# A change to a kernel

A Trainium2 kernel in Tile for eight cores. Each change is traced through the code before it is run; then its result is given, and at the end why.

## The reference

~~~python
import numpy as np
import jax
import jax.numpy as jnp
def _softmax(x, axis=-1):
    return jax.nn.softmax(x, axis=axis)
def _gelu(x):
    return jax.nn.gelu(x, approximate=True)
def _silu(x):
    return jax.nn.silu(x)
def _sigmoid(x):
    return jax.nn.sigmoid(x)
def _layernorm(x, axis=-1, eps=1e-05):
    m = jnp.mean(x, axis=axis, keepdims=True)
    v = jnp.var(x, axis=axis, keepdims=True)
    return (x - m) / jnp.sqrt(v + eps)
def _scatter_add(tgt, idx, src, axis=0):
    return tgt.at[idx].add(src)
def _segment_sum(src, seg, n):
    return jax.ops.segment_sum(src, seg, n)
kernel_name = 'mk_seq_preln_d1_jaxref_r8_d3fe8d'
def setup_float32(seed: int=0):
    np.random.seed(seed)
    _w = jnp.asarray
    def _L0_attn_setup():
        import jax, jax.numpy as jnp
        import numpy as np
        H = 8
        LN_EPS = 1e-05
        key = jax.random.key(0)
        ks = jax.random.split(key, 4)
        B, S, D = (4, 256, 128)
        x = jax.random.normal(ks[0], (B, S, D), dtype=jnp.float32)
        sc = 1.0 / np.sqrt(D)
        Wq = jax.random.normal(ks[1], (D, D), dtype=jnp.float32) * sc
        Wk = jax.random.normal(ks[2], (D, D), dtype=jnp.float32) * sc
        Wv = jax.random.normal(ks[3], (D, D * H), dtype=jnp.float32) * sc
        return {'x': x, 'Wq': Wq, 'bq': jnp.zeros((D,), jnp.float32), 'Wk': Wk, 'bk': jnp.zeros((D,), jnp.float32), 'Wv': Wv, 'bv': jnp.zeros((D * H,), jnp.float32), 'gamma': jnp.ones((D,), jnp.float32), 'beta': jnp.zeros((D,), jnp.float32)}
    _L0_attn_in = _L0_attn_setup()
    def _L0_ffn_setup():
        import jax, jax.numpy as jnp
        import numpy as np
        NUM_EXPERTS = 8
        TOP_K = 2
        D_MODEL = 128
        D_HID = 512
        BATCH, SEQ = (2, 256)
        key = jax.random.key(0)
        ks = jax.random.split(key, 5)
        s = 0.02
        return {'x': jax.random.normal(ks[0], (BATCH, SEQ, D_MODEL), dtype=jnp.float32), 'Wg': jax.random.normal(ks[1], (D_MODEL, NUM_EXPERTS), dtype=jnp.float32) * s, 'bg': jnp.zeros((NUM_EXPERTS,), dtype=jnp.float32), 'W0': jax.random.normal(ks[2], (NUM_EXPERTS, D_MODEL, D_HID), dtype=jnp.float32) * s, 'b0': jnp.zeros((NUM_EXPERTS, D_HID), dtype=jnp.float32), 'W1': jax.random.normal(ks[3], (NUM_EXPERTS, D_MODEL, D_HID), dtype=jnp.float32) * s, 'b1': jnp.zeros((NUM_EXPERTS, D_HID), dtype=jnp.float32), 'W2': jax.random.normal(ks[4], (NUM_EXPERTS, D_HID, D_MODEL), dtype=jnp.float32) * s, 'b2': jnp.zeros((NUM_EXPERTS, D_MODEL), dtype=jnp.float32)}
    _L0_ffn_in = _L0_ffn_setup()
    _d = {'L0_attn_x': _L0_attn_in['x'], 'L0_attn_Wq': _L0_attn_in['Wq'], 'L0_attn_bq': _L0_attn_in['bq'], 'L0_attn_Wk': _L0_attn_in['Wk'], 'L0_attn_bk': _L0_attn_in['bk'], 'L0_attn_Wv': _L0_attn_in['Wv'], 'L0_attn_bv': _L0_attn_in['bv'], 'L0_attn_gamma': _L0_attn_in['gamma'], 'L0_attn_beta': _L0_attn_in['beta'], 'L0_ffn_Wg': _L0_ffn_in['Wg'], 'L0_ffn_bg': _L0_ffn_in['bg'], 'L0_ffn_W0': _L0_ffn_in['W0'], 'L0_ffn_b0': _L0_ffn_in['b0'], 'L0_ffn_W1': _L0_ffn_in['W1'], 'L0_ffn_b1': _L0_ffn_in['b1'], 'L0_ffn_W2': _L0_ffn_in['W2'], 'L0_ffn_b2': _L0_ffn_in['b2']}
    _x0 = _d['L0_attn_x']
    _d['L0_attn_x'] = jax.random.normal(jax.random.fold_in(jax.random.key(0), 1), (2, 2048, 128), dtype=_x0.dtype)
    del _x0
    return _d
def reference_float32(L0_attn_x, L0_attn_Wq, L0_attn_bq, L0_attn_Wk, L0_attn_bk, L0_attn_Wv, L0_attn_bv, L0_attn_gamma, L0_attn_beta, L0_ffn_Wg, L0_ffn_bg, L0_ffn_W0, L0_ffn_b0, L0_ffn_W1, L0_ffn_b1, L0_ffn_W2, L0_ffn_b2):
    def _L0_attn_ref(x, Wq, bq, Wk, bk, Wv, bv, gamma, beta):
        import jax, jax.numpy as jnp
        import numpy as np
        H = 8
        LN_EPS = 1e-05
        B, S, D = x.shape
        dk = D // H
        mu = jnp.mean(x, axis=-1, keepdims=True)
        var = jnp.mean(jnp.square(x - mu), axis=-1, keepdims=True)
        xn = (x - mu) * jax.lax.rsqrt(var + LN_EPS) * gamma + beta
        q = (xn @ Wq + bq).reshape(B, S, H, dk).transpose(0, 2, 1, 3)
        k = (xn @ Wk + bk).reshape(B, S, H, dk).transpose(0, 2, 1, 3)
        v = (xn @ Wv + bv).reshape(B, S, H, D).transpose(0, 2, 1, 3)
        scores = jnp.einsum('bhsd,bhtd->bhst', q, k) / jnp.sqrt(jnp.asarray(dk, x.dtype))
        p = jax.nn.softmax(scores, axis=-1)
        att = jnp.einsum('bhst,bhtd->bhsd', p, v)
        out = att.reshape(S, B, D, H).sum(axis=-1).reshape(B, S, D)
        return out
    def _L0_ffn_ref(x, Wg, bg, W0, b0, W1, b1, W2, b2):
        import jax, jax.numpy as jnp
        import numpy as np
        NUM_EXPERTS = 8
        TOP_K = 2
        D_MODEL = 128
        D_HID = 512
        BATCH, SEQ = (2, 256)
        n, s, d = x.shape
        gate_logits = x @ Wg + bg
        top_vals, top_idx = jax.lax.top_k(gate_logits, TOP_K)
        w = jax.nn.softmax(top_vals, axis=-1)
        combine = jnp.sum(jax.nn.one_hot(top_idx, NUM_EXPERTS, dtype=x.dtype) * w[..., None], axis=-2)
        xf = x.reshape(n * s, d)
        h = jnp.einsum('td,edh->eth', xf, W0) + b0[:, None, :]
        g = jax.nn.silu(jnp.einsum('td,edh->eth', xf, W1) + b1[:, None, :])
        y = jnp.einsum('eth,ehd->etd', h * g, W2) + b2[:, None, :]
        out = jnp.einsum('te,etd->td', combine.reshape(n * s, NUM_EXPERTS), y)
        return out.reshape(n, s, d)
    x = L0_attn_x
    x = x + _L0_attn_ref(_layernorm(x, axis=-1), L0_attn_Wq, L0_attn_bq, L0_attn_Wk, L0_attn_bk, L0_attn_Wv, L0_attn_bv, L0_attn_gamma, L0_attn_beta)
    x = x + _L0_ffn_ref(_layernorm(x, axis=-1), L0_ffn_Wg, L0_ffn_bg, L0_ffn_W0, L0_ffn_b0, L0_ffn_W1, L0_ffn_b1, L0_ffn_W2, L0_ffn_b2)
    return x
_drawn_inputs = setup_float32
def setup_float32(seed=0):
    import zlib
    import numpy as np
    out = dict(_drawn_inputs(seed))
    spreads = {'L0_attn_bq': (0.0, 0.1),
     'L0_attn_bk': (0.0, 2.0),
     'L0_attn_bv': (0.0, 0.1),
     'L0_attn_gamma': (1.0, 0.2),
     'L0_attn_beta': (0.0, 0.1),
     'L0_ffn_bg': (0.0, 0.1),
     'L0_ffn_b0': (0.0, 0.8),
     'L0_ffn_b1': (0.0, 0.8),
     'L0_ffn_b2': (0.0, 0.493)}
    factors = {'L0_ffn_W0': 6.904, 'L0_ffn_W1': 6.964, 'L0_ffn_W2': 6.312}
    for name, (base, spread) in spreads.items():
        noise = np.random.default_rng([zlib.crc32(name.encode()), seed]).standard_normal(out[name].shape)
        drawn = base * np.exp(spread * noise) if base else spread * noise
        out[name] = jnp.asarray(drawn.astype(out[name].dtype))
    for name, factor in factors.items():
        out[name] = (out[name] * factor).astype(out[name].dtype)
    return out
def setup_inputs():
    return {k: jnp.asarray(v).astype(jnp.bfloat16) for k, v in setup_float32(0).items()}
def reference(**inputs):
    out = reference_float32(**{k: v.astype(jnp.float32) for k, v in inputs.items()})
    return jax.tree.map(lambda v: v.astype(jnp.bfloat16), out)
~~~

## The kernel

This version passes the check below. Lines that stand in the diff are not repeated here, as marked.

~~~python
import concourse.bass as bass
import concourse.tile as tile
from concourse import mybir
from concourse.masks import make_identity
F32 = mybir.dt.float32
BF16 = mybir.dt.bfloat16
F16 = mybir.dt.float16
U32 = mybir.dt.uint32
AF = mybir.ActivationFunctionType
OP = mybir.AluOpType
AX = mybir.AxisListType
EPS = 1e-5
SHIFT = 7.0
def input_shard_spec():
    hp = ("core_b", "hbm")
    return {
        "L0_attn_x": ("core_a", None, None),
        "L0_attn_Wq": (None, hp),
        "L0_attn_bq": (hp,),
        "L0_attn_Wk": (None, hp),
        "L0_attn_bk": (hp,),
        "L0_attn_Wv": (None, hp),
        "L0_attn_bv": (hp,),
    }
def kernel(tc, ins, outs):
    nc = tc.nc
    x = ins["L0_attn_x"]
    out = outs[0]
    pe, dve, act, pool, sp = nc.tensor, nc.vector, nc.scalar, nc.gpsimd, nc.sync
    import contextlib
    with contextlib.ExitStack() as st:
        cst = st.enter_context(tc.sbuf_pool(name="cst", bufs=1))
        wrk = st.enter_context(tc.sbuf_pool(name="wrk", bufs=2))
        ppool = st.enter_context(tc.sbuf_pool(name="pp", bufs=3))
        psS = st.enter_context(tc.psum_pool(name="psS", bufs=2))
# ... lines 36 to 59 stand in the diff
        w1b = cst.tile([128, 8, 512], BF16, name="w1b")
        w0b = cst.tile([128, 8, 512], BF16, name="w0b")
        W0, W1, W2 = ins["L0_ffn_W0"], ins["L0_ffn_W1"], ins["L0_ffn_W2"]
        wg = cst.tile([128, 8], BF16, name="wg")
        wgb = cst.tile([128, 8], BF16, name="wgb")
        b2 = cst.tile([8, 128], BF16, name="b2")
        sp.dma_start(out=w1s[0:127], in_=W1[:, 0:127, :].rearrange("e d h -> d e h"))
        sp.dma_start(out=w1b[0:127], in_=W1[:, 127:128, :].rearrange("e o h -> o e h").broadcast_to([127, 8, 512]))
        sp.dma_start(out=w0s[0:127], in_=W0[:, 0:127, :].rearrange("e d h -> d e h"))
# ... lines 69 to 167 stand in the diff
            for n in ns:
                dve.bn_stats(stt_[:, n, :], xt[:, n, :])
            for n in ns:
                dve.bn_aggr(mv[:, n, :], stt_[:, n, :])
# ... lines 172 to 247 stand in the diff
            dve.reciprocal(rec[:], pv[:, :, 16])
# ... lines 249 to 255 stand in the diff
            dve.bn_aggr(m2[:], bs[:])
            ve = wrk.tile([128, 1], F32, name="ve")
# ... lines 258 to 274 stand in the diff
            lgs = wrk.tile([128, 8], F32, name="lgs")
            dve.tensor_copy(lgs[:], lg[:])
# ... lines 277 to 312 stand in the diff
                g = psP.tile([128, 512], F32, name="g", tag="g")[:]
                h = psP.tile([128, 512], F32, name="h", tag="h")[:]
# ... lines 315 to 322 stand in the diff
                    hc = wrk.tile([128, 512], BF16, name="hc")
                    act.copy(hc[:], h)
                    dve.tensor_tensor(uu[:], sl[:], hc[:], OP.mult)
                else:
                    dve.tensor_tensor(uu[:], sl[:], h, OP.mult)
            else:
                t = wrk.tile([128, 512], F32, name="t")
                act.activation(t[:], g, AF.Tanh, scale=0.5)
                s = wrk.tile([128, 512], F32, name="s")
                dve.scalar_tensor_tensor(s[:], t[:], 1.0, g, OP.add, OP.mult)
                dve.tensor_tensor(uu[:], s[:], h, OP.mult)
            d[("u", e)] = uu
        def ffn_down(un, e):
            d = ST[un]
            uu = d.pop(("u", e))
            y = psP.tile([128, 128], F32, name="yt", tag="y")
            for j in range(4):
                pe.matmul(y[:], uu[:, j * 128 : j * 128 + 128], w2s[:, e, j, :], start=(j == 0), stop=(j == 3))
            acc = d["x1"]
            if e == 7:
                acc = cst.tile([128, 128], BF16, name=f"res{un}")
                d["res"] = acc
            dve.scalar_tensor_tensor(acc[:], y[:], d["cc"][:, e : e + 1], d["x1"][:], OP.mult, OP.add)
        outr = out[:, :, :].rearrange("b s d -> (b s) d").rearrange("(r h p u) d -> h u p r d", r=8, h=2, u=2)
        def send(un):
            hl, u = un // 2, un % 2
            res = ST[un]["res"]
            ev = cst.tile([128, 8, 128], BF16, name=f"ev{un}")
            with tc.collective(replica_groups=[list(range(8))], shared_outs=[ev[:]], sems=1) as cc:
                (recv,) = cc.sems
# ... lines 353 to 418 stand in the diff
~~~

## The check

Each version is built for the chip and then run in the instruction-level simulator with its race detector on. The run must end, and the outputs must be finite and agree with the reference within bounds. A version can fail by a data race, a semaphore race, a deadlock, NaN or inf, wrong values, a read of memory that it has not written, or a refusal by the build. The simulator fills memory that was never written with NaN and refuses most reads of bytes that still belong to an earlier tile. Tile gives a tile its slot at its first write; tiles of one tag take their slots in the order in which the code first writes them, while other ready work may be reordered; a deadlock over slots is found when the kernel is built.

## Change 1, to the kernel above

~~~diff
--- before.py
+++ after.py
@@ -36,24 +36,29 @@
         psP = st.enter_context(tc.psum_pool(name="psP", bufs=1))
         xt = cst.tile([128, 16, 128], BF16, name="xt")
         xsrc = x[0].rearrange("(p n) d -> p n d", n=16)
-        wqkv = cst.tile([128, 2, 32], BF16, name="wqkv")
+        wr = cst.tile([128, 3, 32], BF16, name="wr")
         wv = cst.tile([128, 256], BF16, name="wv")
         gb = cst.tile([128, 2], BF16, name="gb")
-        brow = cst.tile([1, 32 + 256], BF16, name="brow")
+        bqp = cst.tile([1, 2, 32], BF16, name="bqp")
+        bvr = cst.tile([1, 256], BF16, name="bvr")
         xr = cst.tile([128, 2, 2, 128], BF16, name="xr")
+        dve.memset(wr[:], 0.0)
+        dve.memset(bqp[:], 0.0)
         sp.dma_start(out=xt[:, 0:4, :], in_=xsrc[:, 0:4, :])
-        act.dma_start(out=wqkv[:, 0, :], in_=ins["L0_attn_Wk"][:, :])
-        pool.dma_start(out=gb[:, 0:1], in_=ins["L0_attn_gamma"][:].rearrange("(p o) -> p o", o=1))
-        sp.dma_start(out=wqkv[:, 1, :], in_=ins["L0_attn_Wq"][:, :])
-        pool.dma_start(out=gb[:, 1:2], in_=ins["L0_attn_beta"][:].rearrange("(p o) -> p o", o=1))
-        sp.dma_start(out=brow[:, 0:32], in_=ins["L0_attn_bq"][:].rearrange("(o c) -> o c", o=1))
+        act.dma_start(out=wr[:, 0, :], in_=ins["L0_attn_Wk"][:, :])
+        with nc.allow_non_contiguous_dma("padded heads"):
+            for h in range(2):
+                act.dma_start(out=wr[:, 1 + h, h * 16 : h * 16 + 16], in_=ins["L0_attn_Wq"][:, h * 16 : h * 16 + 16])
+        sp.dma_start(out=gb[:, 0:1], in_=ins["L0_attn_gamma"][:].rearrange("(p o) -> p o", o=1))
         sp.dma_start(out=xt[:, 4:8, :], in_=xsrc[:, 4:8, :])
-        sp.dma_start(out=brow[:, 32:288], in_=ins["L0_attn_bv"][:].rearrange("(o c) -> o c", o=1))
+        sp.dma_start(out=gb[:, 1:2], in_=ins["L0_attn_beta"][:].rearrange("(p o) -> p o", o=1))
+        for h in range(2):
+            sp.dma_start(out=bqp[:, h, h * 16 : h * 16 + 16], in_=ins["L0_attn_bq"][h * 16 : h * 16 + 16].rearrange("(o c) -> o c", o=1))
         sp.dma_start(out=wv[:], in_=ins["L0_attn_Wv"][:, :])
         sp.dma_start(out=xt[:, 8:16, :], in_=xsrc[:, 8:16, :])
+        sp.dma_start(out=bvr[:], in_=ins["L0_attn_bv"][:].rearrange("(o c) -> o c", o=1))
         pid = sp.partition_id()
         xrows = x[0][bass.ds((pid % 4) * 512, 512), :]
-        sp.dma_start(out=xr[:], in_=xrows.rearrange("(h p u) d -> p h u d", h=2, u=2))
         w1s = cst.tile([128, 8, 512], BF16, name="w1s")
         w0s = cst.tile([128, 8, 512], BF16, name="w0s")
         w2s = cst.tile([128, 8, 4, 128], BF16, name="w2s")
@@ -69,99 +74,100 @@
         sp.dma_start(out=w0b[0:127], in_=W0[:, 127:128, :].rearrange("e o h -> o e h").broadcast_to([127, 8, 512]))
         sp.dma_start(out=w1s[127:128, :, :], in_=ins["L0_ffn_b1"][:, :].unsqueeze(0))
         sp.dma_start(out=w0s[127:128, :, :], in_=ins["L0_ffn_b0"][:, :].unsqueeze(0))
+        sp.dma_start(out=xr[:], in_=xrows.rearrange("(h p u) d -> p h u d", h=2, u=2))
         sp.dma_start(out=wg[0:127], in_=ins["L0_ffn_Wg"][0:127, :])
+        dve.memset(wgb[:], 0.0)
+        sp.dma_start(out=wgb[0:127], in_=ins["L0_ffn_Wg"][127:128, :].broadcast_to([127, 8]))
         sp.dma_start(out=wg[127:128], in_=ins["L0_ffn_bg"][:].unsqueeze(0))
         sp.dma_start(out=b2[:], in_=ins["L0_ffn_b2"][:, :])
         sp.dma_start(out=w2s[:], in_=W2[:, :, :].rearrange("e (j p) d -> p e j d", p=128))
+        scr = cst.tile([128, 1], F32, name="scr")
         zz = cst.tile([128, 512], BF16, name="zz")
-        dve.memset(zz[:], 0.0)
-        scr = cst.tile([128, 1], F32, name="scr")
+        idb = cst.tile([128, 128], BF16, name="idb")
+        idf = cst.tile([128, 128], F32, name="idf")
+        amat = cst.tile([128, 128], F32, name="amat")
+        gw = cst.tile([128, 128], F32, name="gw")
+        wvf = cst.tile([128, 32], F32, name="wvf")
+        bvs = cst.tile([1, 32], F32, name="bvs")
+        ones1 = cst.tile([1, 128], F32, name="ones1")
+        oneb = cst.tile([1, 1], BF16, name="oneb")
+        mhalf = cst.tile([128, 8], F32, name="mhalf")
+        ebase = cst.tile([128, 1], F32, name="ebase")
+        vall = cst.tile([128, 16, 2, 17], F16, name="vall")
+        iota = cst.tile([128, 8], F32, name="iota")
+        kT = cst.tile([128, 2048], BF16, name="kT")
+        qT = [cst.tile([128, 2048], BF16, name=f"qT{h}") for h in range(2)]
+        xff = [cst.tile([128, 128], F32, name=f"xff{u}") for u in range(4)]
+        dve.memset(idb[:], 0.0)
+        pool.affine_select(out=idb[:], in_=idb[:], compare_op=OP.not_equal, fill=1.0, base=0, pattern=[[-1, 128]], channel_multiplier=1)
         dve.memset(scr[:], 1.0)
         act.activation(scr[:], scr[:], AF.Sqrt)
-        for _ in range(14):
-            wm = psP.tile([128, 512], F32, name="wm", tag="y")
-            pe.matmul(wm[:], zz[:, 0:128], zz[:], start=True, stop=True)
-        idb = cst.tile([128, 128], BF16, name="idb")
-        idf = cst.tile([128, 128], F32, name="idf")
-        make_identity(nc, idf[:])
-        dve.tensor_copy(idb[:], idf[:])
-        amat = cst.tile([128, 128], F32, name="amat")
-        dve.tensor_scalar(amat[:], idf[:], idf[:, 127:128], None, OP.subtract)
-        wx = cst.tile([128, 416], F32, name="wx")
-        dve.memset(wx[:], 0.0)
-        bmat = cst.tile([128, 128], F32, name="bmat")
-        pool.memset(bmat[:], 0.0)
-        e127 = cst.tile([1, 128], F32, name="e127")
-        pool.memset(e127[:], 0.0)
-        pool.memset(e127[:, 127:128], 1.0)
-        mhalf = cst.tile([128, 8], F32, name="mhalf")
+        dve.memset(zz[:], 0.0)
+        for j in range(6):
+            wm = psP.tile([128, 512], F32, name="wm", tag=("y", "h")[j % 2])
+            for _ in range(2):
+                pe.matmul(wm[:], zz[:, 0:128], zz[:], start=True, stop=True)
+        dve.memset(kT[96:128, :], 1.0)
+        dve.memset(qT[0][96:128, 0:1024], -4.0 * SHIFT / 32.0)
+        dve.tensor_copy(idf[:], idb[:])
+        dve.tensor_scalar(amat[:], idf[:], 1.0 / 128.0, None, OP.subtract)
+        pool.memset(oneb[:], 1.0)
+        pool.memset(ones1[:], 1.0)
         pool.memset(mhalf[:], -0.5)
-        vall = cst.tile([128, 16, 2, 17], F16, name="vall")
-        pool.memset(vall[:], 1.0)
-        iota = cst.tile([128, 8], F32, name="iota")
-        for e in range(8):
-            pool.memset(iota[:, e : e + 1], float(e))
-        xff = [cst.tile([128, 128], F32, name=f"xff{u}") for u in range(4)]
-        for u in range(4):
-            pool.memset(xff[u][:], 1.0)
-        kT = cst.tile([128, 2048], BF16, name="kT")
-        qT = [cst.tile([128, 2048], BF16, name=f"qT{h}") for h in range(2)]
-        pool.memset(kT[96:128, :], 1.0)
-        pool.memset(qT[0][96:128, :], -4.0 * SHIFT / 32.0)
-        pool.memset(qT[1][96:128, :], -4.0 * SHIFT / 32.0)
-        pool.memset(wgb[:], 0.0)
-        wraw = cst.tile([128, 96], F32, name="wraw")
-        gw = cst.tile([128, 96], F32, name="gw")
-        bsum = cst.tile([1, 64], F32, name="bsum")
-        wxh = cst.tile([128, 416], BF16, name="wxh")
-        wxl = cst.tile([128, 416], BF16, name="wxl")
+        pool.memset(ebase[:], 2.718281828459045)
+        pool.memset(vall[:, 0:8], 1.0)
         gbf = cst.tile([128, 2], F32, name="gbf")
-        wps = psP.tile([128, 96], F32, name="wps", tag="pv")
-        def prep_w():
-            dve.tensor_copy(gbf[:], gb[:])
-            dve.tensor_copy(wraw[:, 0:64], wqkv[:].rearrange("p a c -> p (a c)"))
-            dve.tensor_reduce(wraw[:, 64:96], wv[:].rearrange("p (c k) -> p c k", k=8), AX.X, OP.add)
-            dve.tensor_copy(bmat[:, 127:128], gbf[:, 1:2])
-            dve.tensor_scalar(gw[:], wraw[:], gbf[:, 0:1], None, OP.mult)
-            pool.tensor_copy(bsum[:, 0:32], brow[:, 0:32])
-            dve.tensor_reduce(bsum[:, 32:64], brow[:, 32:288].rearrange("p (c k) -> p c k", k=8), AX.X, OP.add)
-            pe.matmul(wps[:], amat[:], gw[:], start=True, stop=False)
-            pe.matmul(wps[:, 32:96], bmat[:], wraw[:, 32:96], start=False, stop=False)
-            pe.matmul(wps[:, 32:96], e127[:], bsum[:], start=False, stop=True)
-            act.copy(wx[:, 0:96].rearrange("p (r c) -> p r c", r=3), wps[:, 0:32].unsqueeze(1).broadcast_to([128, 3, 32]))
-            for h in range(2):
-                o = 128 + h * 128
-                act.copy(
-                    wx[:, o : o + 96].rearrange("p (r c) -> p r c", r=3)[:, :, h * 16 : h * 16 + 16],
-                    wps[:, 32 + h * 16 : 48 + h * 16].unsqueeze(1).broadcast_to([128, 3, 16]),
-                )
-            act.copy(wx[:, 384:416], wps[:, 64:96])
-            dve.tensor_copy(wxh[:], wx[:])
-            dve.tensor_tensor(wxl[:], wx[:], wxh[:], OP.subtract)
-        xnh = cst.tile([128, 16, 128], BF16, name="xnh")
-        xnl = cst.tile([128, 16, 128], BF16, name="xnl")
-        xf = cst.tile([128, 16, 128], F32, name="xf")
-        xTh = cst.tile([128, 2048], BF16, name="xTh")
-        xTl = cst.tile([128, 2048], BF16, name="xTl")
+        wh = cst.tile([128, 3, 96], BF16, name="wh")
+        wvh = cst.tile([128, 32], BF16, name="wvh")
+        wvl = cst.tile([128, 32], BF16, name="wvl")
+        wr3 = cst.tile([128, 2, 96], BF16, name="wr3")
+        bq3 = cst.tile([1, 2, 96], BF16, name="bq3")
+        wl = cst.tile([128, 3, 96], BF16, name="wl")
+        qb = cst.tile([128, 2], F32, name="qb")
+        bvb = cst.tile([128, 32], F32, name="bvb")
+        xrb = cst.tile([128, 2, 2, 128], F32, name="xrb")
+        xT = cst.tile([128, 2048], BF16, name="xT")
+        Rb = cst.tile([96, 2048], F32, name="Rb")
         stt_ = cst.tile([128, 16, 6], F32, name="bnst")
         mv = cst.tile([128, 16, 2], F32, name="mv")
         vv = cst.tile([128, 16], F32, name="vv")
         rr = cst.tile([128, 16], F32, name="rr")
-        def proj(dst, wo, c, late=False):
-            sl = slice(c * 512, c * 512 + 512)
-            if late:
-                ps = psP.tile([128, 512], F32, name="ps", tag="h")
-            else:
-                ps = psS.tile([128, 1024], F32, name="S", tag="S")
-            pe.matmul(ps[:, 0:512], wxh[:, wo : wo + 128], xTh[:, sl], start=True, stop=False)
-            pe.matmul(ps[:, 0:512], wxl[:, wo : wo + 128], xTh[:, sl], start=False, stop=False)
-            pe.matmul(ps[:, 0:512], wxh[:, wo : wo + 128], xTl[:, sl], start=False, stop=True)
-            if late:
-                dve.tensor_copy(dst[0:96, sl], ps[0:96, 0:512])
-            else:
-                act.copy(dst[0:96, sl], ps[0:96, 0:512])
-            lo = slice(64, 96) if wo == 0 else slice(32, 64)
-            dve.tensor_tensor(dst[lo, sl], ps[lo, 0:512], dst[lo, sl], OP.subtract)
+        wps = {}
+        def prep_w1():
+            dve.tensor_copy(gbf[:], gb[:])
+            dve.tensor_scalar(gw[:, 0:96], wr[:].rearrange("p a c -> p (a c)"), gbf[:, 0:1], None, OP.mult)
+            wps["k"] = psP.tile([128, 128], F32, name="wps", tag="pv")
+            pe.matmul(wps["k"][:, 0:96], amat[:], gw[:, 0:96], start=True, stop=True)
+            rep = wps["k"][:, 0:96].rearrange("p (a c) -> p a c", a=3).unsqueeze(2).broadcast_to([128, 3, 3, 32])
+            act.copy(wh[:].rearrange("p a (r c) -> p a r c", r=3), rep)
+            dve.tensor_tensor(wl[:].rearrange("p a (r c) -> p a r c", r=3), rep, wh[:].rearrange("p a (r c) -> p a r c", r=3), OP.subtract)
+        def prep_qb():
+            dve.tensor_copy(wr3[:].rearrange("p a (r c) -> p a r c", r=3), wr[:, 1:3, :].unsqueeze(2).broadcast_to([128, 2, 3, 32]))
+            dve.tensor_copy(bq3[:].rearrange("p a (r c) -> p a r c", r=3), bqp[:].unsqueeze(2).broadcast_to([1, 2, 3, 32]))
+            t = psP.tile([128, 2], F32, name="qbp", tag="y")
+            for h in range(2):
+                pe.matmul(t[0:96, h : h + 1], wr3[:, h, :], gb[:, 1:2],
+                          start=(h == 0), stop=False, skip_group_check=True)
+                pe.matmul(t[0:96, h : h + 1], bq3[:, h, :], oneb[:],
+                          start=False, stop=(h == 1), skip_group_check=True)
+            dve.tensor_copy(qb[0:96, :], t[0:96, :])
+        def prep_v():
+            dve.tensor_reduce(wvf[:], wv[:].rearrange("p (c k) -> p c k", k=8), AX.X, OP.add)
+            dve.tensor_scalar(gw[:, 96:128], wvf[:], gbf[:, 0:1], None, OP.mult)
+            t = psP.tile([128, 32], F32, name="wvp", tag="pv")
+            pe.matmul(t[:], amat[:], gw[:, 96:128], start=True, stop=True)
+            dve.tensor_copy(wvh[:], t[:])
+            dve.tensor_tensor(wvl[:], t[:], wvh[:], OP.subtract)
+        def prep_bv():
+            dve.tensor_reduce(bvs[:], bvr[:].rearrange("p (c k) -> p c k", k=8), AX.X, OP.add)
+            t = psP.tile([128, 32], F32, name="bvp", tag="y")
+            pe.matmul(t[:], gbf[:, 1:2].broadcast_to([128, 128]), wvf[:], start=True, stop=False)
+            pe.matmul(t[:], ones1[:], bvs[:], start=False, stop=True)
+            dve.tensor_copy(bvb[:], t[:])
+            for h in range(2):
+                dve.tensor_tensor(
+                    xrb[:, h].rearrange("p u (a b) -> p (u a) b", b=16), xr[:, h].rearrange("p u (a b) -> p (u a) b", b=16),
+                    bvb[:, h * 16 : h * 16 + 16].unsqueeze(1).broadcast_to([128, 16, 16]), OP.add)
         def stats(c):
             ns = range(4 * c, 4 * c + 4)
             cs = slice(4 * c, 4 * c + 4)
@@ -172,76 +178,99 @@
             dve.tensor_scalar(vv[:, cs], mv[:, cs, 1], 1.0 + EPS, EPS * EPS, OP.mult, OP.add)
             if c < 2:
                 act.activation(vv[:, cs], vv[:, cs], AF.Sqrt)
-                dve.reciprocal(rr[:, cs], vv[:, cs])
             else:
                 pool.tensor_tensor(rr[:, cs], vv[:, cs], mhalf[:, 0:4], OP.pow)
-        def norm(c):
+        def rstd(c):
+            cs = slice(4 * c, 4 * c + 4)
+            dve.reciprocal(rr[:, cs], vv[:, cs])
+        def trans(c, eng):
+            th = psP.tile([128, 512], BF16, name="th", tag="g")
+            for k in range(4):
+                pe.transpose(th[:, k * 128 : k * 128 + 128], xt[:, 4 * c + k, :], idb[:])
+            eng(xT[:, c * 512 : c * 512 + 512], th[:])
+        def rbc(c, eng):
+            rp = psP.tile([128, 512], F32, name="rp", tag="h")
+            for k in range(4):
+                n = 4 * c + k
+                pe.transpose(rp[0:96, k * 128 : k * 128 + 128], rr[:, n : n + 1].broadcast_to([128, 96]), idf[:])
+            eng(Rb[:, c * 512 : c * 512 + 512], rp[0:96, :])
+        def proj_mm(j, c, ps):
+            sl = slice(c * 512, c * 512 + 512)
+            pe.matmul(ps[0:96, :], wh[:, j, :], xT[:, sl], start=True, stop=False)
+            pe.matmul(ps[0:96, :], wl[:, j, :], xT[:, sl], start=False, stop=True)
+        def proj_tmp(c, ps):
+            tmp = wrk.tile([96, 512], F32, name="ptmp", tag="ptmp", bufs=3)
+            dve.tensor_tensor(tmp[:], ps[0:96, :], Rb[:, c * 512 : c * 512 + 512], OP.mult)
+            return tmp
+        def proj_hi(j, c, tmp, eng):
+            sl = slice(c * 512, c * 512 + 512)
+            if j == 0:
+                (act.copy if eng is act else eng.tensor_copy)(kT[0:96, sl], tmp[:])
+            elif eng is act:
+                act.activation(qT[j - 1][0:96, sl], tmp[:], AF.Identity, bias=qb[0:96, j - 1 : j])
+            else:
+                eng.tensor_scalar(qT[j - 1][0:96, sl], tmp[:], qb[0:96, j - 1 : j], None, OP.add)
+        def proj_lo(j, c, tmp, eng):
+            sl = slice(c * 512, c * 512 + 512)
+            if j == 0:
+                eng.tensor_tensor(kT[64:96, sl], tmp[64:96, :], kT[64:96, sl], OP.subtract)
+            else:
+                dst = qT[j - 1][32:64, sl]
+                eng.scalar_tensor_tensor(dst, tmp[32:64, :], qb[32:64, j - 1 : j], dst, OP.add, OP.subtract)
+        def proj_all(j, c, tag, hi, lo):
+            ps = psP.tile([128, 512], F32, name="pj", tag=tag)
+            proj_mm(j, c, ps)
+            tmp = proj_tmp(c, ps)
+            proj_hi(j, c, tmp, hi)
+            proj_lo(j, c, tmp, lo)
+        def vproj(c, tag):
             ns = range(4 * c, 4 * c + 4)
             cs = slice(4 * c, 4 * c + 4)
-            for n in ns:
-                dve.tensor_scalar(xf[:, n, :], xt[:, n, :], mv[:, n, 0:1], rr[:, n : n + 1], OP.subtract, OP.mult)
-            dve.memset(xf[:, cs, 127:128], 1.0)
-            dve.tensor_copy(xnh[:, cs, :], xf[:, cs, :])
-            (dve if c == 0 else pool).tensor_tensor(xnl[:, cs, :], xf[:, cs, :], xnh[:, cs, :], OP.subtract)
-            th = psP.tile([128, 512], BF16, name="th", tag="g")
-            tl = psP.tile([128, 512], BF16, name="tl", tag="h")
-            for k, n in enumerate(ns):
-                pe.transpose(th[:, k * 128 : k * 128 + 128], xnh[:, n, :], idb[:])
-            act.copy(xTh[:, c * 512 : c * 512 + 512], th[:])
-            for k, n in enumerate(ns):
-                last = pe.transpose(tl[:, k * 128 : k * 128 + 128], xnl[:, n, :], idb[:])
-            if c < 1:
-                dve.tensor_copy(xTl[:, c * 512 : c * 512 + 512], tl[:])
-            else:
-                act.copy(xTl[:, c * 512 : c * 512 + 512], tl[:])
-        def vproj(c):
-            ns = range(4 * c, 4 * c + 4)
-            cs = slice(4 * c, 4 * c + 4)
-            vp = psP.tile([128, 4, 32], F32, name="vp", tag="y")
+            vp = psP.tile([128, 4, 32], F32, name="vp", tag=tag)
             for k, n in enumerate(ns):
                 tsl = slice(n * 128, n * 128 + 128)
-                pe.matmul(vp[:, k, :], xTh[:, tsl], wxh[:, 384:416], start=(k == 0), stop=False, skip_group_check=True)
-                pe.matmul(vp[:, k, :], xTh[:, tsl], wxl[:, 384:416], start=False, stop=False, skip_group_check=True)
-                pe.matmul(vp[:, k, :], xTl[:, tsl], wxh[:, 384:416], start=False, stop=(k == 3), skip_group_check=True)
-            dve.tensor_copy(vall[:, cs, :, 0:16], vp[:].rearrange("p k (h c) -> p k h c", h=2))
+                pe.matmul(vp[:, k, :], xT[:, tsl], wvh[:], start=(k == 0), stop=False, skip_group_check=True)
+                pe.matmul(vp[:, k, :], xT[:, tsl], wvl[:], start=False, stop=(k == 3), skip_group_check=True)
+            dve.tensor_tensor(vall[:, cs, :, 0:16], vp[:].rearrange("p k (h c) -> p k h c", h=2),
+                              rr[:, cs].unsqueeze(2).unsqueeze(3).broadcast_to([128, 4, 2, 16]), OP.mult)
         wgf = cst.tile([128, 8], F32, name="wgf")
         b2f = cst.tile([8, 128], F32, name="b2f")
         b2g = cst.tile([8, 128], F32, name="b2g")
-        def prep_experts():
-            sp.dma_start(out=wgb[0:127], in_=ins["L0_ffn_Wg"][127:128, :].broadcast_to([127, 8]))
-            for e in range(8):
-                for ws, wb in ((w1s, w1b), (w0s, w0b)):
-                    pool.tensor_tensor(ws[0:127, e, :], ws[0:127, e, :], wb[0:127, e, :], OP.subtract)
-                if e == 0:
-                    pool.tensor_tensor(wgf[:], wg[:], wgb[:], OP.subtract)
-                    pool.tensor_scalar(b2f[:], b2[:], 2.0, None, OP.mult)
-                    pool.tensor_copy(b2g[:], b2[:])
+        def prep_expert(e):
+            for ws, wb in ((w1s, w1b), (w0s, w0b)):
+                pool.tensor_tensor(ws[0:127, e, :], ws[0:127, e, :], wb[0:127, e, :], OP.subtract)
+        def prep_gate():
+            pool.tensor_tensor(wgf[:], wg[:], wgb[:], OP.subtract)
+            pool.tensor_scalar(b2f[:], b2[:], 2.0, None, OP.mult)
+            pool.tensor_copy(b2g[:], b2[:])
         P_ = {}
-        def step_qk(un, i, half=None):
+        S_ = {}
+        PV = {}
+        ST = {}
+        def qk(un, st):
             hl, u = un // 2, un % 2
             s = psS.tile([128, 1024], F32, name="S", tag="S")
-            cols = range(2) if half is None else (half,)
-            w = 512 * len(cols)
-            for k, c in enumerate(cols):
+            for k, (i, c) in enumerate(st):
                 o = u * 1024 + c * 512
                 pe.matmul(s[:, k * 512 : k * 512 + 512], kT[:, i * 128 : i * 128 + 128], qT[hl][:, o : o + 512], start=True, stop=True)
+            S_[(un, tuple(st))] = s
+        def ex(un, st):
+            s = S_.pop((un, tuple(st)))
             p = ppool.tile([128, 1024], F16, name="p", tag="p")
-            act.activation(p[:, 0:w], s[:, 0:w], AF.Exp, scale=0.25)
-            P_[(un, i, half)] = p
-        PV = {}
-        def step_pv(un, i, half=None):
+            act.activation(p[:], s[:], AF.Exp, scale=0.25)
+            P_[(un, tuple(st))] = p
+        def pvs(un, st, stop=False):
             hl = un // 2
             first = un not in PV
             if first:
                 PV[un] = psP.tile([128, 8, 17], F32, name="pvt", tag="pv")
             pv = PV[un]
-            p = P_.pop((un, i, half))
-            for k in range(8 if half is None else 4):
-                s8 = k + (4 * half if half is not None else 0)
-                pe.matmul(pv[:, s8, :], p[:, k * 128 : k * 128 + 128], vall[:, i, hl, :],
-                          start=(first and k == 0), stop=(i == 15), skip_group_check=True)
-        ST = {}
-        def ffn_pre(un):
+            p = P_.pop((un, tuple(st)))
+            for k, (i, c) in enumerate(st):
+                for m in range(4):
+                    pe.matmul(pv[:, c * 4 + m, :], p[:, k * 512 + m * 128 : k * 512 + m * 128 + 128], vall[:, i, hl, :],
+                              start=(first and k == 0 and m == 0), stop=stop, skip_group_check=True)
+        def pre_a(un):
             hl, u = un // 2, un % 2
             pv = PV.pop(un)
             rec = wrk.tile([128, 8], F32, name="rec")
@@ -249,7 +278,7 @@
             x1 = wrk.tile([128, 128], F32, name="x1")
             x1v = x1[:].rearrange("p (a b) -> p a b", a=8)
             dve.tensor_tensor(x1v, pv[:, :, 0:16], rec[:].unsqueeze(2).broadcast_to([128, 8, 16]), OP.mult)
-            dve.tensor_tensor(x1[:], x1[:], xr[:, hl, u, :], OP.add)
+            dve.tensor_tensor(x1[:], x1[:], xrb[:, hl, u, :], OP.add)
             bs = wrk.tile([128, 6], F32, name="bs")
             m2 = wrk.tile([128, 2], F32, name="m2")
             dve.bn_stats(bs[:], x1[:])
@@ -258,17 +287,19 @@
             dve.tensor_scalar(ve[:], m2[:, 1:2], EPS, None, OP.add)
             rs = wrk.tile([128, 1], F32, name="rs")
             pool.tensor_tensor(rs[:], ve[:], mhalf[:, 0:1], OP.pow)
+            ST[un] = dict(x1=x1, m2=m2, rs=rs)
+        def pre_b(un):
+            d = ST[un]
             xn = xff[un]
-            dve.tensor_scalar(xn[:], x1[:], m2[:, 0:1], rs[:], OP.subtract, OP.mult)
-            dve.memset(xn[:, 127:128], 1.0)
+            dve.tensor_scalar(xn[:, 0:127], d["x1"][:, 0:127], d["m2"][:, 0:1], d["rs"][:], OP.subtract, OP.mult)
             tp = psP.tile([128, 128], F32, name="tp", tag="y")
             pe.transpose(tp[:], xn[:], idf[:])
             xTb = wrk.tile([128, 128], BF16, name="xTb")
             xTf = wrk.tile([128, 128], F32, name="xTf")
             dve.tensor_copy(xTb[:], tp[:])
             dve.tensor_copy(xTf[:], tp[:])
-            ST[un] = dict(x1=x1, xTb=xTb, xTf=xTf)
-        def ffn_gate(un):
+            d["xTb"], d["xTf"] = xTb, xTf
+        def gate_a(un):
             d = ST[un]
             lg = psP.tile([128, 8], F32, name="lg", tag="y")
             pe.matmul(lg[:], d["xTf"][:], wgf[:], start=True, stop=True)
@@ -277,36 +308,41 @@
             m8 = wrk.tile([128, 8], F32, name="m8")
             i8 = wrk.tile([128, 8], U32, name="i8")
             dve.max(m8[:], lgs[:])
+            df = wrk.tile([128, 1], F32, name="df")
+            dve.tensor_tensor(df[:], m8[:, 1:2], m8[:, 0:1], OP.subtract)
+            e_ = wrk.tile([128, 1], F32, name="ex")
+            pool.tensor_tensor(e_[:], ebase[:], df[:], OP.pow)
             dve.max_index(i8[:], m8[:], lgs[:])
             idx = wrk.tile([128, 2], F32, name="idx")
             dve.tensor_copy(idx[:], i8[:, 0:2])
-            df = wrk.tile([128, 1], F32, name="df")
-            dve.tensor_tensor(df[:], m8[:, 1:2], m8[:, 0:1], OP.subtract)
-            ex = wrk.tile([128, 1], F32, name="ex")
-            act.activation(ex[:], df[:], AF.Exp)
+            d["ex"], d["idx"] = e_, idx
+        def gate_b(un):
+            d = ST[un]
+            e_, idx = d["ex"], d["idx"]
             sm = wrk.tile([128, 1], F32, name="sm")
-            dve.tensor_scalar(sm[:], ex[:], 1.0, 2.0 if un < 3 else 1.0, OP.add, OP.mult)
+            dve.tensor_scalar(sm[:], e_[:], 1.0, 2.0 if un < 3 else 1.0, OP.add, OP.mult)
             w1 = wrk.tile([128, 1], F32, name="w1")
             dve.reciprocal(w1[:], sm[:])
             w2 = wrk.tile([128, 1], F32, name="w2")
-            dve.tensor_tensor(w2[:], w1[:], ex[:], OP.mult)
+            dve.tensor_tensor(w2[:], w1[:], e_[:], OP.mult)
             c1 = wrk.tile([128, 8], F32, name="c1")
             cc = wrk.tile([128, 8], F32, name="cc")
             dve.tensor_scalar(c1[:], iota[:], idx[:, 0:1], w1[:], OP.is_equal, OP.mult)
             dve.tensor_scalar(cc[:], iota[:], idx[:, 1:2], w2[:], OP.is_equal, OP.mult)
             dve.tensor_tensor(cc[:], cc[:], c1[:], OP.add)
+            d["cc"] = cc
+        def gate_c(un):
+            d = ST[un]
             ct = psP.tile([8, 128], F32, name="ct", tag="y")
-            pe.transpose(ct[:], cc[:], idf[:])
+            pe.transpose(ct[:], d["cc"][:], idf[:])
             cts = wrk.tile([8, 128], F32, name="cts")
             dve.tensor_copy(cts[:], ct[:])
             bp = psP.tile([128, 128], F32, name="bp", tag="y")
             pe.matmul(bp[:], cts[:], (b2f if un < 3 else b2g)[:], start=True, stop=True)
             dve.tensor_tensor(d["x1"][:], d["x1"][:], bp[:], OP.add)
-            d["cc"] = cc
         def ffn_up(un, e):
             d = ST[un]
-            last = un == 3
-            if last:
+            if un == 3:
                 gh = psS.tile([128, 1024], F32, name="S", tag="S")
                 g, h = gh[:, 0:512], gh[:, 512:1024]
             else:
@@ -315,8 +351,12 @@
             for ps, w in ((g, w1s), (h, w0s)):
                 for j in range(4):
                     pe.matmul(ps[:, j * 128 : j * 128 + 128], w[:, e, j * 128 : j * 128 + 128], d["xTb"][:], start=(j == 0), stop=(j == 3), skip_group_check=True)
+            d[("gh", e)] = (g, h)
+        def ffn_nl(un, e):
+            d = ST[un]
+            g, h = d.pop(("gh", e))
             uu = wrk.tile([128, 512], BF16, name="uu")
-            if last:
+            if un == 3:
                 sl = wrk.tile([128, 512], BF16, name="sl")
                 act.activation(sl[:], g, AF.Silu)
                 if e % 2 == 1:
@@ -353,66 +393,145 @@
                 cc.remote_dma_broadcast_einops(ev[:], res[:], remote_sem=recv, repeat="R p f -> S p R f")
                 cc.wait_inc(recv, 16, acquire=[ev[:]])
             sp.dma_start(out=outr[hl, u], in_=ev[:])
-        def ffn_piece(un, i):
-            if i == 1:
-                ffn_pre(un)
-            elif i == 2:
-                ffn_gate(un)
-            if i >= 2 and i < 10:
-                ffn_up(un, i - 2)
-            if i >= 3 and i < 11:
-                ffn_down(un, i - 3)
-            if i == 11:
-                send(un)
+        ET = mybir.EngineType
+        st.enter_context(tc.manual_schedule(engines={ET.PE, ET.Activation, ET.DVE, ET.Pool}))
+        acp, dcp = act.copy, dve.tensor_copy
         stats(0)
-        prep_w()
+        trans(0, acp)
+        prep_w1()
+        prep_qb()
+        rstd(0)
+        rbc(0, acp)
+        s0 = psS.tile([128, 1024], F32, name="S", tag="S")
+        proj_mm(0, 0, s0[:, 0:512])
+        proj_mm(1, 0, s0[:, 512:1024])
+        tk = proj_tmp(0, s0[:, 0:512])
+        tq = proj_tmp(0, s0[:, 512:1024])
+        proj_hi(1, 0, tq, act)
+        proj_hi(0, 0, tk, act)
+        proj_lo(1, 0, tq, dve)
+        proj_lo(0, 0, tk, pool)
+        trans(1, acp)
         stats(1)
-        norm(0)
-        proj(kT, 0, 0)
-        proj(qT[0], 128, 0)
-        norm(1)
-        vproj(0)
-        for i in range(4):
-            step_qk(0, i, 0)
-        proj(kT, 0, 1)
-        proj(qT[0], 128, 1)
-        for i in range(4):
-            step_pv(0, i, 0)
+        rstd(1)
+        act.activation(scr[:], scr[:], AF.Exp)
+        A = [[(0, 0), (1, 0)], [(2, 0), (3, 0)], [(0, 1), (1, 1)], [(2, 1), (3, 1)]]
+        F = [[(i, 0), (i, 1)] for i in range(16)]
+        qk(0, A[0])
+        qk(0, A[1])
+        ex(0, A[0])
+        rbc(1, acp)
+        prep_v()
+        ps1 = psP.tile([128, 512], F32, name="pj", tag="y")
+        proj_mm(1, 1, ps1)
+        tq = proj_tmp(1, ps1)
+        proj_hi(1, 1, tq, dve)
+        proj_lo(1, 1, tq, dve)
+        ex(0, A[1])
+        qk(0, A[2])
+        vproj(0, "y")
+        qk(0, A[3])
+        ex(0, A[2])
+        proj_all(0, 1, "h", dve, pool)
+        pvs(0, A[0])
+        pvs(0, A[1])
+        trans(2, acp)
         stats(2)
-        norm(2)
-        vproj(1)
-        for i in range(4):
-            step_qk(0, i, 1)
-            step_pv(0, i, 1)
-        proj(kT, 0, 2)
+        ex(0, A[3])
+        qk(0, F[4])
+        rbc(2, acp)
+        vproj(1, "y")
+        pvs(0, A[2])
+        pvs(0, A[3])
+        qk(0, F[5])
+        ex(0, F[4])
+        pool.memset(vall[:, 8:16], 1.0)
+        proj_all(0, 2, "h", dve, pool)
+        trans(3, dcp)
         stats(3)
-        step_qk(0, 4)
-        norm(3)
-        prep_experts()
-        for i in range(5, 8):
-            step_qk(0, i)
-            step_pv(0, i - 1)
-        vproj(2)
-        proj(kT, 0, 3, late=True)
+        pvs(0, F[4])
+        qk(0, F[6])
+        ex(0, F[5])
+        rbc(3, dcp)
+        vproj(2, "y")
+        pvs(0, F[5])
+        qk(0, F[7])
+        ex(0, F[6])
+        proj_all(0, 3, "h", dve, pool)
+        pvs(0, F[6])
+        dve.memset(qT[0][96:128, 1024:2048], -4.0 * SHIFT / 32.0)
+        dve.memset(qT[1][96:128, :], -4.0 * SHIFT / 32.0)
+        for u in range(4):
+            pool.memset(xff[u][:, 127:128], 1.0)
+        for e in range(8):
+            pool.memset(iota[:, e : e + 1], float(e))
+        prep_gate()
+        extra = {8: lambda: vproj(3, "y"), 9: lambda: proj_all(1, 2, "g", dve, dve), 10: lambda: proj_all(1, 3, "h", dve, dve),
+                 11: prep_bv, 12: lambda: proj_all(2, 0, "g", dve, dve), 13: lambda: proj_all(2, 1, "h", dve, dve)}
         for i in range(8, 16):
-            step_qk(0, i)
-            step_pv(0, i - 1)
-            if i == 9:
-                vproj(3)
-            if i == 10:
-                proj(qT[0], 128, 2, late=True)
-            if i == 11:
-                proj(qT[0], 128, 3, late=True)
-        for un in range(1, 4):
-            for i in range(16):
-                step_qk(un, i)
-                if i > 0:
-                    step_pv(un, i - 1)
-                else:
-                    step_pv(un - 1, 15)
-                ffn_piece(un - 1, i)
-                if un == 1 and i in (11, 12, 13, 14):
-                    proj(qT[1], 256, i - 11, late=True)
-        step_pv(3, 15)
-        for i in range(16):
-            ffn_piece(3, i)
+            qk(0, F[i])
+            ex(0, F[i - 1])
+            prep_expert(i - 8) if i < 14 else None
+            pvs(0, F[i - 1])
+            if i in extra:
+                extra[i]()
+        G = [(un, i) for un in range(1, 4) for i in range(16)]
+        ev = {}
+        def at(g, f, *a):
+            ev.setdefault(g, []).append((f, a))
+        for un in range(3):
+            o = 16 * (un + 1)
+            at(o, pre_a, un)
+            at(o + 1, pre_b, un)
+            at(o + 2, gate_a, un)
+            at(o + 3, gate_b, un)
+            at(o + 4, gate_c, un)
+            for e in range(8):
+                at(o + 2 + 2 * e, ffn_up, un, e)
+                at(o + 2 + 2 * e, ffn_nl, un, e)
+                at(o + 4 + 2 * e, ffn_down, un, e)
+            at(o + 19, send, un)
+        at(17, prep_expert, 6)
+        at(19, prep_expert, 7)
+        at(21, lambda: proj_all(3 - 1, 2, "y", dve, dve))
+        at(23, lambda: proj_all(3 - 1, 3, "y", dve, dve))
+        def run(evs, kinds):
+            for f, a in evs:
+                if f in kinds:
+                    f(*a)
+        seq = [(0, F[15])] + [(un, F[i]) for un, i in G]
+        qk(*seq[1])
+        for k in range(48):
+            g = 16 + k
+            evs = ev.get(g, [])
+            ex(*seq[k])
+            pvs(*seq[k], stop=(seq[k][1] is F[15]))
+            for f, a in evs:
+                if f in (pre_a, ffn_up, ffn_nl):
+                    f(*a)
+            if k + 2 < len(seq):
+                qk(*seq[k + 2])
+            for f, a in evs:
+                if f not in (pre_a, ffn_up, ffn_nl):
+                    f(*a)
+        ex(*seq[48])
+        pvs(*seq[48], stop=True)
+        pre_a(3)
+        for g in range(64, 68):
+            for f, a in ev.get(g, []):
+                f(*a)
+            if g == 64:
+                pre_b(3)
+        ffn_up(3, 0)
+        gate_a(3)
+        ffn_up(3, 1)
+        ffn_nl(3, 0)
+        gate_b(3)
+        gate_c(3)
+        for e in range(8):
+            ffn_down(3, e)
+            if e + 1 < 8:
+                ffn_nl(3, e + 1)
+            if e + 2 < 8:
+                ffn_up(3, e + 2)
+        send(3)
~~~

### Trace

1. The diff in order.
 - Loads: `wr` [128,3,32] and `bqp` [1,2,32] replace `wqkv`/`brow`; `bvr` is new; `xr` loads later.
 - Constants: `wgb` is zeroed on DVE; `idb` comes from `affine_select`; `amat` becomes I - 1/128; warm-up tiles alternate tags y/h; `xff`, `vall` and `qT` fills are split.
 - Preparation: `prep_w1`, `prep_qb`, `prep_v`, `prep_bv` use tags pv and y.
 - Projection: raw `xT`, row-broadcast `Rb`, `ptmp` with three slots.
 - Attention: `qk`/`ex`/`pvs` take lists of (key tile, column half).
 - FFN: split into `pre_a/b`, `gate_a/b/c`, `ffn_up/nl/down`.
 - Driver: `manual_schedule` on PE, Activation, DVE and Pool.

2. Weights. `wr` is zeroed, then Wk fills slot 0 and the Wq halves fill `wr[:,1,0:16]` and `wr[:,2,16:32]`; every byte has a writer. `amat.T @ gw` is gamma·W minus its column mean, which moves the centring of x into W. Raw x is bf16, so `xT` is exact, and `wh`+`wl` carry W. Scaling by `Rb` then restores the row factor. Is the factor right? `vv = var(1+EPS)+EPS²` is the square of the product of the two layernorm denominators, and its root is inverted by `reciprocal` (c<2) or pow -0.5. It holds.

3. Biases. Beta and bk reach k only as a term constant over the keys for a query, which softmax cancels. For q, `qb` gets `wr3.T @ beta` plus bq. Four matmuls share one bank with only the first `start=True`. Does h=1 add to stale data? The Trainium skill's PSUM page says a first matmul clears the bank's bits in its quadrants, and a later flagless one overwrites where the bit is clear. Column 0 starts, adds; column 1 overwrites, adds. `oneb` is filled by Pool and `bq3` by DVE before them. For v, softmax weights sum to 1, so `bvb` = beta·Wv + bv can be added to `xr`; `xrb[:,h]` covers 2·8 blocks of 16 with `bvb[:,16h:16h+16]`, matching `x1v`'s eight blocks of 16.

4. Layout of the score product. `kT` rows 0:32 and 32:64 are high parts, 64:96 low, 96:128 ones. `qT` rows 0:32 and 64:96 are high, 32:64 low, 96:128 -0.875. The sum is hi·hi + hi·lo + lo·hi - 28, and scale 0.25 makes the shift -7. `proj_lo` computes `(tmp+qb)-dst` on 32:64, after `proj_hi` in every call. Its operands share a start partition. Are tail rows filled before use? `qT[0][96:128,0:1024]` precedes unit 0; columns 1024:2048 and `qT[1]` are filled before the i=8 loop, ahead of unit 1.

5. Operand legality. `rep` is [128,3,3,32]: three free dimensions, one PSUM input, the other in SBUF. `proj_tmp` and `vproj` likewise read one PSUM tensor. Pool's calls (`proj_lo`, pow, `affine_select`, memsets, `prep_expert`, `prep_gate`) touch only SBUF. `rbc` transposes a step-0 [128,96] view to 96 by 128 fp32 in one bank. Matmul pairs match: bf16/bf16, F32/F32, F16/F16. Nothing illegal appears.

6. Slots, since order is now fixed. In straight code like this, a slot deadlock needs a tile whose first write stands before the last use of the tile it replaces, or in the same instruction. psS has two slots: s0, A0, A1, A2, A3, F4, F5, and so on.
 - `qk(A1)` replaces s0, read by both `proj_tmp` calls earlier.
 - `qk(A2)` follows `ex(A0)`, `qk(A3)` follows `ex(A1)`, `qk(F4)` follows `ex(A2)`, `qk(F5)` follows `ex(A3)`.
 - `qk(F8)` follows `ex(F6)`; `qk(seq[1])` follows `ex(F14)`.
 - At k=0 `ex(seq[0])` precedes `qk(seq[2])`; at k=46 `ex(seq[46])` precedes `qk(seq[48])`.
 - The tail: `ffn_up(3,2)` comes after `ffn_nl(3,0)`.

7. Probability tiles, three slots: A3 replaces A0, whose `pvs` is earlier; F4 replaces A1, F5 replaces A2, both consumed. From F4 on, consumption trails by at most two. Tag pv: `wps`, `wvp`, then `pvt`; at g=16 `pre_a(0)` is issued before `pvs(1,F0)` at g=17. Accumulation: `start` only at the first `m`; halves c=1 find clear bits and overwrite, then add through all 16 key tiles. Unit 0 covers keys 0 to 3 through A, 4 to 15 through F, each half once.

8. Tags g, h, y. Chunk c=1: `rbc(1)` on h is copied by ACT, then `proj_all(0,1,"h")`, then `rbc(2)` after `proj_tmp`. On y: `ps1`, `vproj(0)`, `vproj(1)` each read before the next. The calls at 21 and 23 read their tile within themselves. `ptmp`: the fourth tile needs a freed slot, and the ACT and Pool reads of `tk` are earlier.

9. FFN timing. Unit 0 has o=16: `pre_b` 17, first `ffn_up` 18, `gate_b` 19, `gate_c` then `ffn_down(0,0)` at 20 in list order, so `cc` exists. `ffn_nl(e+1)` precedes `ffn_down(e)` in a step: two `uu` live against two slots. Expert 7 goes down at o+18, while the next unit's `cc` is written at o+19 and `x1` at o+16, two live each. After seq, g=64 runs down(2,6), up and nl(2,7), `pre_b(3)`; 66 runs down(2,7); 67 sends. Does `ev` in `send` hide the event dict? It is local there. Experts 6 and 7 are prepared at 17 and 19, used at 30 and 32.

10. Unwritten reads. `xff` columns 0:127 come from `pre_b`, 127 from Pool's memset. `vall[:,8:16]` is filled before `vproj(2)`, and its columns 0:16 for tile 12 at i=8 before `pvs(F12)` at i=13. `wgb` row 127 is zeroed by the memset. `ebase`, `mhalf`, `iota` have writers before use. Removed names (`wxh`, `xTl`, `last`) have no readers left in the printed lines.

11. Space shrinks: `xf`, `xnh`, `xnl`, `xTl` leave, while `Rb`, `xrb` and `ptmp` add less. The collective keeps its one semaphore; every core issues the four sends in the same order.

12. Weighing: no place led to a failure. The riskiest new access is the fixed-order reuse of the two S slots around `qk(*seq[k + 2])`, closed by `ex(*seq[k])` standing first in the same trip. Residual doubt lies in how the manual schedule treats the collective. The forecast is a pass.

Verdict before the run: it passes the check (chance of passing: 80 in 100).

### Result

The version passed the check.

## Why change 1 passed

A near version gave wrong values:

~~~text
AssertionError: relative error 2.858584e-01 > 2e-2
assert 0.2858584151511166 < 0.02
~~~

From that version to this one:

~~~diff
--- before.py
+++ after.py
@@ -77,4 +77,5 @@
         sp.dma_start(out=xr[:], in_=xrows.rearrange("(h p u) d -> p h u d", h=2, u=2))
         sp.dma_start(out=wg[0:127], in_=ins["L0_ffn_Wg"][0:127, :])
+        dve.memset(wgb[:], 0.0)
         sp.dma_start(out=wgb[0:127], in_=ins["L0_ffn_Wg"][127:128, :].broadcast_to([127, 8]))
         sp.dma_start(out=wg[127:128], in_=ins["L0_ffn_bg"][:].unsqueeze(0))
@@ -116,5 +117,4 @@
         pool.memset(ebase[:], 2.718281828459045)
         pool.memset(vall[:, 0:8], 1.0)
-        pool.memset(wgb[:], 0.0)
         gbf = cst.tile([128, 2], F32, name="gbf")
         wh = cst.tile([128, 3, 96], BF16, name="wh")
~~~

The easiest place to break is the gate weight `wgb`. Two writers overlap: `dve.memset(wgb[:], 0.0)` covers all 128 rows, and the DMA into `wgb[0:127]` broadcasts row 127 of Wg. The result is right only if the memset comes first, so that rows 0 to 126 keep the broadcast and row 127 keeps zero.

Tile orders two overlapping writes in the order in which the code traces them. Here the memset stands on the line just before the DMA, so the DMA waits for it.

In the near version `pool.memset(wgb[:], 0.0)` stands after the DMA, next to `pool.memset(vall[:, 0:8], 1.0)`. Tile orders that pair as well, so nothing races, but zero lands last. `wgf = wg - wgb` then lacks the subtraction. Column 127 of `xff` is 1.0 and carries the bias, so dropping the row-127 term leaves the logits wrong, and with them the chosen experts and their weights. The message fits: a finite relative error of 2.858584e-01 against 2e-2, with no race and no NaN.

The kernel before the change traced `pool.memset(wgb[:], 0.0)` early and issued the DMA later, inside `prep_experts`. The change moves that DMA up to the loads, so the memset had to move too.

On a chip. No chip run of this version is shown, and a pass in the simulator leaves that open.

The trace in hindsight. The forecast was right. Step 10 comes nearest, with "`wgb` row 127 is zeroed by the memset", but it checks only that row has a writer; it never asks which of the overlapping writes to rows 0 to 126 comes last, the point on which the near version failed. Step 1 lists "`wgb` is zeroed on DVE" without following the order.

Step 12's "no place led to a failure" agrees with the run, and its doubt over the manual schedule and the collective is settled for the simulator. Its riskiest access, the S slots, is not where the near version broke. Step 11's "add less" holds: 20 KiB per partition leaves with the named tiles, 16 KiB arrives. One detail of step 9 is off: "two live each" holds for `x1` only, since by its own numbers the last read of `cc`, at o+18, comes before the next unit's write at o+19; two slots suffice either way.

To carry over. When a load moves ahead of or behind a fill of the same tile, check which of the two overlapping writes is traced last: Tile keeps that order without any race, so a fill placed after the load silently erases it.
